# A change to a kernel

A Trainium2 kernel in raw Bass. Each change is traced through the code before it is run; then its result is given, and at the end why.

## The kernel

This version passes the check below. Parts that the changes do not touch are left out, as marked.

~~~python
from contextlib import ExitStack
# ... lines 2 to 7 stand in the diff
ALU = mybir.AluOpType
ACT = mybir.ActivationFunctionType
AX = mybir.AxisListType
P = 128
NB, S, D = 4, 512, 256
H, HD = 16, 16
SC = 64
T = NB * S
NT = T // P
QT = S // P
KD = D // P
NE, FF = 8, 1024
KF = FF // P
HG = 4
NU = H // HG
UNITS = NB * NU
# ... lines 24 to 29 stand in the diff
Q_PART = (0, 0, 1, 1, 0, 2)
K_PART = (0, 1, 0, 1, 2, 0)
ROWS = HD * len(Q_PART)
MROWS = ROWS + 3
# ... lines 34 to 40 stand in the diff
    ctx = ExitStack()
    KB = 1024
    BASE = 16512
    R_CONST = BASE
    R_Q = R_CONST + 11 * KB + 768
    R_K = R_Q + 64 * KB
    R_V = R_K + 64 * KB
    R_O = R_V + 16 * KB
# ... lines 49 to 51 left out
    place = {}
    def sb(name, cols, dt, region, rows=P):
        width = cols * (2 if dt == BF16 else 4)
        at = place.get(region, region)
        place[region] = at + (width + 31) // 32 * 32
        return nc.alloc_sbuf_tensor_at(name, [rows, cols], dt, offset=at)
    def sem(name):
        return ctx.enter_context(nc.semaphore(name))
    def ds(start, n):
        return slice(start, start + n) if isinstance(start, int) else bass.ds(start, n)
# ... lines 62 to 67 stand in the diff
    ltri = sb("ltri", P, BF16, R_CONST)
    onesb = sb("onesb", P, BF16, R_CONST)
# ... lines 70 to 72 left out
    numbers = sb("numbers", NSLOT, F32, R_CONST, 1)
# ... lines 74 to 84 left out
    more = sb("more", NE, F32, R_CONST)
# ... lines 86 to 93 left out
    wide = sb("wide", NSLOT * NE, F32, R_CONST, 1)
    wide2 = sb("wide2", NSLOT * NE, F32, R_CONST, 1)
# ... lines 96 to 109 stand in the diff
    vu = [None, None]
    for i in (1, 0):
        vu[i] = sb(f"vu{i}", QT * H * VW, F32, R_K)
    xTb = [sb(f"xTb{b}", KD * S, F32, R_K) for b in range(NB)]
    assert place[R_K] <= R_K + 32 * KB
    oT = sb("oT", NB * NU * S, F32, R_O)
    probs = [sb(f"probs{i}", S, F32, R_P) for i in range(8)]
    Y_REG = R_K + 48 * KB
# ... lines 118 to 124 stand in the diff
    place[LATE] = LATE
    wo_s = sb("wo_s", wn, F32, LATE)
# ... lines 127 to 139 left out
    place[X_REG] = X_REG
# ... lines 141 to 149 left out
    place[X_REG] = X_REG + 16 * KB
# ... lines 151 to 153 left out
    place[R_P] = R_P
    probs2 = [sb(f"probs2_{i}", S, F32, R_P) for i in range(8)]
    assert place[X_REG] <= LATE
    place[Y_REG] = Y_REG
    osb = [sb(f"osb{i}", D, F32, Y_REG) for i in range(2)]
    o2 = [sb(f"o2_{i}", D, F32, Y_REG) for i in range(2)]
    ybuf = [sb(f"ybuf{i}", D, F32, Y_REG) for i in range(QT)]
    xTs = sb("xTs", KD * S, F32, Y_REG)
    rec = [sb(f"rec{i}", H, F32, Y_REG) for i in range(2)]
    bst = [sb(f"bst{i}", 6, F32, Y_REG) for i in range(QT)]
    mv = sb("mv", 2 * QT, F32, Y_REG)
# ... lines 165 to 171 stand in the diff
    w1c = [sb(f"w1c{i}", KD * FF, F32, R_O) for i in range(2)]
    hidT = [sb(f"hidT{i}", FF, F32, R_O) for i in range(2)]
# ... lines 174 to 176 left out
    mt = sb("mt", 2 * NSLOT, F32, R_O)
# ... lines 178 to 184 left out
    ps = ctx.enter_context(nc.psum_tensor("ps", [P, 8, 512], F32))
# ... lines 186 to 190 left out
    s_w = [sem(f"w{n}_loaded") for n in "qkv"]
    s_pad = sem("pad_ready")
    s_padded = sem("metas_padded")
    s_late = sem("late_weights_loaded")
# ... lines 195 to 243 left out
    s_planned = sem("plan_ready")
    s_we = sem("expert_weights_loaded")
    s_mt = [sem(f"meta_loaded_{n}") for n in range(len(META_GROUPS))]
    s_g = [sem(f"x_gathered_{n}") for n in range(2)]
    s_tpx = sem("tile_x_turned")
# ... lines 249 to 255 stand in the diff
    s_fin = [sem(f"sums_loaded_{b}") for b in range(NB)]
    s_fs = sem("final_stats")
# ... lines 258 to 264 left out
    s_out = sem("output_stored")
    s_xT = [sem(f"xT_loaded_{b}") for b in range(NB)]
# ... lines 267 to 279 stand in the diff
    s_e = sem("scores_ready")
    s_exp = sem("probs_ready")
# ... lines 282 to 290 left out
    def max_slot(w, k):
        turned = w if k >= TURN_AT else max(w - 1, 0)
        return TILES * w + k + turned
# ... lines 294 to 310 stand in the diff
            for r in range(3):
# ... lines 312 to 323 stand in the diff
            sp.dma_start(xTb[b][:, :].rearrange("p (k n) -> p k n", k=KD),
                         xT.rearrange("(k p) n -> p k n", p=P)[:, :, b * S:(b + 1) * S]).then_inc(s_xT[b], 16)
        def load_w(w_s, w, s):
            sp.dma_start(w_s[:, :].rearrange("p (k n) -> p k n", k=KD), w.rearrange("(k p) n -> p k n", p=P)).then_inc(s, 16)
        load_w(wq_s, wqT, s_w[0])
        load_w(wk_s, wkT, s_w[1])
        load_w(wv_s, wvT, s_w[2])
        load_x(1)
        sp.wait_ge(s_pad, 1)
        sp.dma_start(metas.rearrange("(p a) c -> p (a c)", p=P), pad_meta[:, :]).then_inc(s_padded, 16)
        def load_residual(b):
# ... lines 335 to 345 stand in the diff
            for b_s, bias, rows in ((bv_s, xbv, SC), (bo_s, xbo, P)):
# ... lines 347 to 370 stand in the diff
        sp.wait_ge(s_k2st, 16)
        for g, r in enumerate(K_PART):
            sp.dma_start(k2st[HD * g:HD * g + HD, :].rearrange("d (h t) -> d h t", h=H),
                         scrk2[:, r].rearrange("(h d) t -> d h t", d=HD)).then_inc(s_k2, 16)
        for b in range(NB):
# ... lines 376 to 382 left out
            for g, r in enumerate(Q_PART):
                sp.dma_start(qst[HD * g:HD * g + HD, ds(b * H * S, H * S)].rearrange("d (h t) -> d h t", h=H),
# ... lines 385 to 417 stand in the diff
        for b in range(NB):
            sp.dma_start(xr_v[:, QT * b:QT * (b + 1), :], acc_v[:, QT * b:QT * (b + 1), :]).then_inc(s_fin[b], 16)
# ... lines 420 to 423 left out
    @block.gpsimd
    def _(pool):
# ... lines 426 to 435 stand in the diff
        pool.tensor_copy(identb[:, :], identf[:, :]).then_inc(s_ident, 1)
        def copy(to, of):
            v = one[0:of.shape[0], :]
            for _ in of.shape[2:]:
                v = v.unsqueeze(1)
            return pool.tensor_tensor(to, of, v.to_broadcast(list(of.shape)), ALU.mult)
# ... lines 442 to 453 stand in the diff
        def fill(ins):
            filled[0] += 1
# ... lines 456 to 474 left out
        def split_q2(b):
            pool.wait_ge(s_q2c[2], b + 1)
            p_v = parts2[:, :].rearrange("p (m r t) -> p m r t", m=KD, r=3)
            pool.tensor_tensor(p_v[:, :, 2, :], q2t[:, :].rearrange("p (m t) -> p m t", m=KD), p_v[:, :, 1, :],
                               ALU.subtract).then_inc(s_q2c[3], 1)
        pool.wait_ge(s_pv, NB * NU * QT)
# ... lines 481 to 530 left out
        def gather(t):
            for group, (lo, hi) in enumerate(META_GROUPS):
                if t == lo:
                    pool.wait_ge(s_mt[group], 16 * (hi - lo))
# ... lines 535 to 539 left out
        def scatter(t):
# ... lines 541 to 543 left out
            pool.indirect_dma_start(acc, bass.IndirectOffsetOnAxis(slot_meta(t, 0).bitcast(U32), 0),
                                    yw[t % 2][:, :], None, **checked(),
                                    compute_op=ALU.add).then_inc(s_sc, 16)
# ... lines 547 to 555 left out
        for b in range(NB):
            sl = slice(QT * b, QT * (b + 1))
# ... lines 558 to 560 left out
            pool.tensor_tensor(fmr[:, sl], fnm[:, sl], frs[:, sl], ALU.mult).then_inc(s_fm, 1)
    @block.scalar
# ... lines 563 to 596 stand in the diff
        def copy_xT(ph, b, pair):
            act.wait_ge(s_tp3[ph], 2 * b + pair + 1)
            act.activation(xTs[:, :].rearrange("p (k t) -> p k t", k=KD)[:, :, 2 * P * pair:2 * P * (pair + 1)],
                           ps[:, 6, :].rearrange("p (k t) -> p k t", k=KD), ACT.Copy).then_inc(s_xTs[ph], 1)
        q_v = parts2[:, :].rearrange("p (m r t) -> p m r t", m=KD, r=3)
        q2t_v = q2t[:, :].rearrange("p (m t) -> p m t", m=KD)
        def q2_out(b, m):
            act.wait_ge(s_q2, 2 * b + m + 1)
            act.wait_ge(s_q2c[3], b)
            act.activation(q2t[:, m * S:(m + 1) * S], ps[:, 7 - m, :], ACT.Identity, bias=bq4_s[:, m:m + 1],
                           scale=SCALE).then_inc(s_q2t, 1)
        def q2_part1(b):
            act.wait_ge(s_q2t, 2 * b + 2)
            act.wait_ge(s_q2st, 16 * b)
            act.activation(q_v[:, :, 0, :], q2t_v, ACT.Copy).then_inc(s_q2c[0], 1)
        def q2_part2(b):
            act.wait_ge(s_q2c[1], b + 1)
            act.activation(q_v[:, :, 1, :], q2t_v, ACT.Copy).then_inc(s_q2c[2], 1)
# ... lines 615 to 635 left out
        def exps2(b):
            for h in range(H):
                act.wait_ge(s_e2, H * b + h + 1)
                if h % HG == 0 and not (isinstance(b, int) and h < 8):
                    act.wait_ge(s_pv2, NU * b + h // HG - 1)
# ... lines 641 to 666 left out
        def copy_xtT(t, j):
            act.wait_ge(s_tpx, t + 1)
            act.activation(xtT[j % 2][:, :], ps[:, 6, 0:D], ACT.Copy).then_inc(s_xtT, 1)
        def gelu(t, j):
            act.wait_ge(s_mm1, t + 1)
# ... lines 672 to 691 stand in the diff
            if t + 2 < NSLOT:
                copy_xtT(t + 2, t + 2)
        for n in range(NT - QT):
            act.wait_ge(s_fm, n // QT + 1)
            act.activation(xr[:, n * D:(n + 1) * D], xr[:, n * D:(n + 1) * D], ACT.Identity, bias=fmr[:, n:n + 1],
                           scale=frs[:, n:n + 1]).then_inc(s_fn, 1)
    @block.vector
    def _(dve):
        def row_max(w, k):
            n, (qt, i) = max_slot(w, k), divmod(k, HG)
            dve.wait_ge(s_mready, n + 1)
            dve.tensor_reduce(nmx[w % 2][:, QT * i + qt:QT * i + qt + 1], ps[:, n % 3, :], AX.X, ALU.max,
                              negate=True).then_inc(s_mfree, 1)
        def max_T(w):
# ... lines 706 to 713 stand in the diff
                row_max(w, k)
            if w > 0 and k == TURN_AT - 1 and w < UNITS:
# ... lines 716 to 734 stand in the diff
            dve.tensor_tensor(v2all[:, :].rearrange("p (b n) -> p b n", b=NB),
                              bank(0, 2)[0:SC, :].rearrange("p (b n) -> p b n", b=NB),
                              bv_s[:, :].unsqueeze(1).to_broadcast([SC, NB, D]), ALU.add).then_inc(s_v2, 1)
            dve.tensor_scalar(bq4_s[:, :], bq_s[:, :], SCALE, None, ALU.mult).then_inc(s_bq4, 1)
        def context_k():
            dve.wait_ge(s_c, 2)
            for m in range(KD):
                dve.tensor_scalar(k2t[:, m * NB * SC:(m + 1) * NB * SC], ps[:, 2, m * NB * SC:(m + 1) * NB * SC],
                                  bk_s[:, m:m + 1], None, ALU.add).then_inc(s_k2c[0], 1)
# ... lines 744 to 748 left out
            dve.tensor_tensor(k2t_v, k2t_v, k_v[:, :, 0, :], ALU.subtract).then_inc(s_k2c[2], 1)
            dve.wait_ge(s_k2c[2], 1)
            dve.tensor_copy(k_v[:, :, 1, :], k2t_v).then_inc(s_k2c[3], 1)
            dve.wait_ge(s_k2c[3], 1)
            dve.tensor_tensor(k_v[:, :, 2, :], k2t_v, k_v[:, :, 1, :], ALU.subtract).then_inc(s_k2c[4], 1)
# ... lines 754 to 770 stand in the diff
                context_k()
        o_out(UNITS - 1)
        def norm_o(ph, n):
            o_v = ps[:, n % 2, :].rearrange("p (h c) -> p h c", c=VW)
            dve.wait_ge(s_tp1[ph], n + 1)
            dve.reciprocal(rec[n % 2][:, :].unsqueeze(2), o_v[:, :, HD:HD + 1]).then_inc(s_rec[ph], 1)
            dve.wait_ge(s_rec[ph], n + 1)
            dve.tensor_tensor(osb[n % 2][:, :].rearrange("p (h d) -> p h d", d=HD), o_v[:, :, 0:HD],
                              rec[n % 2][:, :].unsqueeze(2).to_broadcast([P, H, HD]), ALU.mult).then_inc(s_on[ph], 1)
        def add_residual(ph, n):
# ... lines 781 to 784 left out
            dve.tensor_tensor(ybuf[t][:, :], ps[:, 4 + n % 2, 0:D], xr[:, n * D:(n + 1) * D], ALU.add).then_inc(s_y[ph], 1)
# ... lines 786 to 789 left out
            if t == QT - 1:
                dve.wait_ge(s_mv[ph], n + 1)
                dve.tensor_scalar(ve[:, :], mv[:, :].rearrange("p (t c) -> p t c", c=2)[:, :, 1], EPS, None,
                                  ALU.add).then_inc(s_ve[ph], 1)
        def normalise(ph, b):
            dve.wait_ge(s_rstd[ph], b + 1)
            for t in range(QT):
                n = QT * b + t
                dve.tensor_scalar(xr[:, n * D:(n + 1) * D], ybuf[t][:, :], mv[:, 2 * t:2 * t + 1], rstd[:, t:t + 1],
                                  ALU.subtract, ALU.mult).then_inc(s_xn[ph], 1)
# ... lines 800 to 841 left out
        def max2_T(b, at=6):
# ... lines 843 to 952 left out
        plan_step(dve.tensor_tensor(wt, numbers[:, :].unsqueeze(2).to_broadcast(tne),
                                    ends[:, :].unsqueeze(1).to_broadcast(tne), ALU.is_ge))
        plan_step(dve.tensor_reduce(planf[0][:, :], wt, AX.X, ALU.add))
        plan_step(dve.tensor_scalar(planf[0][:, :], planf[0][:, :], float(NE - 1), None, ALU.min))
        plan_step(dve.tensor_copy(plan[0][:, :], planf[0][:, :]))
        plan_step(dve.tensor_tensor(wt2, wt, spare[:, :].unsqueeze(1).to_broadcast(tne), ALU.mult))
        plan_step(dve.tensor_reduce(planf[1][:, :], wt2, AX.X, ALU.add))
# ... lines 960 to 980 stand in the diff
            sl = slice(QT * b, QT * (b + 1))
            dve.wait_ge(s_fin[b], 16)
# ... lines 983 to 989 left out
            dve.tensor_scalar(fve[:, sl], var, EPS, None, ALU.add).then_inc(s_fv, 1)
            dve.tensor_scalar(fnm[:, sl], mean, -1.0, None, ALU.mult).then_inc(s_fv, 1)
        dve.wait_ge(s_fm, NB)
        for n in range(NT - QT, NT):
            dve.tensor_scalar(xr[:, n * D:(n + 1) * D], xr[:, n * D:(n + 1) * D], frs[:, n:n + 1], fmr[:, n:n + 1],
                              ALU.mult, ALU.add).then_inc(s_fl, 1)
    @block.tensor
    def _(pe):
# ... lines 998 to 1009 stand in the diff
            pe.matmul(ps[0:TILES, n % 3, 0:P], nmx[w % 2][:, :], identf[:, :], start=True, stop=True).then_inc(s_mready, 1)
        def maxima(t):
            w, k = divmod(t, TILES)
            if w < UNITS:
                max_tile(w, k)
            if w > 0 and k == TURN_AT - 1 and w < UNITS:
# ... lines 1016 to 1059 stand in the diff
            if kt == 0:
                pe.wait_ge(s_oev, u)
            if u % NU == 0 and kt % 2 == 0:
                pe.wait_ge(s_vev, 2 * b + kt // 2 + 1)
            pe.wait_ge(s_exp, HG * (g + 1))
            for i in range(HG):
                at = (kt * H + u % NU * HG + i) * VW
                mm = pe.matmul(ps[VW * i:VW * (i + 1), 7, :], vu[b % 2][:, at:at + VW], probs[g % 2 * HG + i][:, :],
                               start=(kt == 0), stop=(kt == QT - 1))
            mm.then_inc(s_pv, 1)
        def context_v():
            pe.wait_ge(s_late, 16 * LATE_LOADS)
            pe.wait_ge(s_mfree, LAST_SLOT + 1)
            for b in range(NB):
                for k in range(KD):
                    mm = pe.matmul(ps[0:SC, b // 2, (b % 2) * D:(b % 2 + 1) * D],
                                   ctx_s[:, k * NB * SC + b * SC:k * NB * SC + (b + 1) * SC],
                                   xwv_s[:, k * D:(k + 1) * D], start=(k == 0), stop=(k == KD - 1))
            mm.then_inc(s_c, 1)
        def context_k():
            for m in range(KD):
                for k in range(KD):
# ... lines 1082 to 1104 stand in the diff
                context_k()
        pv(UNITS * QT - 1)
        pe.wait_ge(s_oev, UNITS)
        def turn_o(ph, n):
            if n >= 2:
                pe.wait_ge(s_on[ph], n - 1)
            for g in range(NU):
                mm = pe.transpose(ps[:, n % 2, g * P:(g + 1) * P],
                                  oT[:, (n // QT * NU + g) * S + n % QT * P:(n // QT * NU + g) * S + (n % QT + 1) * P],
                                  identf[:, :])
            mm.then_inc(s_tp1[ph], 1)
        def turn_back(ph, n):
# ... lines 1117 to 1119 left out
            for k in range(KD):
                mm = pe.transpose(ps[:, 2 + n % 2, k * P:(k + 1) * P], osb[n % 2][:, k * P:(k + 1) * P], identf[:, :])
            mm.then_inc(s_tp2[ph], 1)
        def out_proj(ph, n):
# ... lines 1124 to 1126 left out
            for k in range(KD):
                mm = pe.matmul(ps[:, 4 + n % 2, 0:D], o2[n % 2][:, k * P:(k + 1) * P],
                               (wo_s, xwo_s)[ph][:, k * D:(k + 1) * D], start=(k == 0), stop=(k == KD - 1))
            mm.then_inc(s_op[ph], 1)
        def turn_x(ph, b, pair):
# ... lines 1132 to 1134 left out
            for i in range(2):
                n = QT * b + 2 * pair + i
                for k in range(KD):
                    mm = pe.transpose(ps[:, 6, k * 2 * P + i * P:k * 2 * P + (i + 1) * P],
# ... lines 1139 to 1150 left out
        def q2_proj(b, m):
            pe.wait_ge(s_xTs[0], 2 * b + 2)
            pe.wait_ge(s_q2t, 2 * b)
            for k in range(KD):
                mm = pe.matmul(ps[:, 7 - m, :], xwq_s[:, k * D + m * P:k * D + (m + 1) * P],
# ... lines 1156 to 1163 left out
        def max2_tile(b, t):
# ... lines 1165 to 1167 left out
            for h in range(H):
                mm = pe.matmul(ps[:, slot + h // 8, (h % 8) * SC:(h % 8 + 1) * SC],
# ... lines 1170 to 1172 left out
        def max2_turn(b, at=6):
            pe.wait_ge(s_m2p, b + 1)
            pe.wait_ge(s_m2c, b)
            for g in range(2):
                mm = pe.transpose(ps[:, at, :].bitcast(BF16)[0:3 * 8 * QT, g * P:(g + 1) * P],
# ... lines 1178 to 1184 left out
        def pv2(b, g):
            pe.wait_ge(s_exp2, H * b + HG * (g + 1))
            pe.wait_ge(s_oev2, NU * b + g + 1)
            for h in range(HG * g, HG * (g + 1)):
                mm = pe.matmul(ps[VW * (h % HG):VW * (h % HG + 1), 7, :], v2u[:, h * VW:(h + 1) * VW],
# ... lines 1190 to 1242 left out
        def logits(b, tiles):
# ... lines 1244 to 1246 left out
            for t in tiles:
                for k in range(KD):
                    mm = pe.matmul(ps[:, 7, t * NE:(t + 1) * NE], xTs[:, k * S + t * P:k * S + (t + 1) * P],
                                   rw_s[:, k * NE:(k + 1) * NE], start=(k == 0), stop=(k == KD - 1))
            if tiles[-1] == QT - 1:
                mm.then_inc(s_lg, 1)
        def positions(b):
            pe.wait_ge(s_rt, RT * b + SEL_STEP)
            at = 64
# ... lines 1256 to 1259 left out
            pe.matmul(ps[:, 7, at:at + QT * NE].rearrange("p (t e) -> p t e", e=NE), onesb[:, :],
                      base[:, :].unsqueeze(1).to_broadcast([P, QT, NE]), start=False, stop=True).then_inc(s_pos, 1)
        pe.wait_ge(s_fill, FILLED)
        pe.wait_ge(s_oev2, NB * NU + 1)
# ... lines 1264 to 1270 left out
        def turn_tile(t, j, turn):
            pe.wait_ge(s_g[j % 2], 16 * (turn + 1))
            if not (isinstance(t, int) and t == 0):
                pe.wait_ge(s_xtT, t)
# ... lines 1275 to 1283 stand in the diff
            for f in range(KF):
                for k in range(KD):
                    mm = pe.matmul(ps[:, 2 * (j % 2) + f // 4, f % 4 * P:(f % 4 + 1) * P],
                                   w1c[j % 2][:, k * FF + f * P:k * FF + (f + 1) * P], xtT[j % 2][:, k * P:(k + 1) * P],
                                   start=(k == 0), stop=(k == KD - 1))
            mm.then_inc(s_mm1, 1)
        def expert_out(t, j):
            e = pe.value_load(plan[0][0:1, ds(t, 1)], min_val=0, max_val=NE - 1)
            pe.wait_ge(s_h, t + 1)
            if not (isinstance(t, int) and t < 2):
# ... lines 1294 to 1311 stand in the diff
        with pe.Fori(1, NSLOT // 4) as i:
            for j in range(4):
                tile(4 * i + j, j, i)
        for t in range(NSLOT // 4 * 4, NSLOT):
            tile(t, t % 4, t // 4)
    ctx.close()
def kernel(x, ctx_1024, L0_attn_w_q, L0_attn_w_k, L0_attn_w_v, L0_attn_w_o, L0_xattn_wq, L0_xattn_bq, L0_xattn_wk,
# ... lines 1319 to 1323 left out
    rows = x.reshape(T, D)
# ... lines 1325 to 1341 left out
~~~

## The check

Each version is built for the chip and then run in the instruction-level simulator with its race detector on. The run must end, and the outputs must be finite and agree with the reference within bounds. A version can fail by a data race, a semaphore race, a deadlock, NaN or inf, wrong values, a read of memory that it has not written, or a refusal by the build. The simulator fills memory that was never written with NaN and refuses most reads of bytes that still belong to an earlier tile. The race detector takes semaphore waits and drains, with what follows from them, as order. Queue order serves between TensorE's matmuls and transposes, except in the row-tile case below; on another engine it does not order a compute instruction's write after an earlier compute instruction's read, whatever the distance. It also counts as data races, when nothing orders them, two engines on one PSUM bank and 32-partition quadrant, reads included; two matmuls from different row tiles of one tiling mode into one bank and quadrant; and two Pool instructions in which different Q7 cores both read or both write the same 16 partitions, the cores being counted from each operand's start partition. A wait on an engine's compute instruction covers its earlier compute instructions. Most reads of SBUF or PSUM bytes last written under another tensor's name are refused, padding included.

## Change 1, to the kernel above

~~~diff
--- before.py
+++ after.py
@@ -2,6 +2,7 @@
 import concourse.bass as bass
 from concourse import mybir
 F32 = mybir.dt.float32
+F32R = mybir.dt.float32r
 BF16 = mybir.dt.bfloat16
 I32 = mybir.dt.int32
 U32 = mybir.dt.uint32
@@ -24,6 +25,9 @@
 TILES = HG * QT
 LEAD = 26
 TURN_AT = 3
+HIGHS = 2 * HD
+MAX_ROWS = 2
+PROJECTIONS = ("q0", "k0", "q1", "k1", "v0", "q2", "k2", "v1", "q3", "k3")
 VW = 32
 SCALE = HD ** -0.5
 EPS = 1e-5
@@ -34,7 +38,7 @@
 CAP = T // P
 NSLOT = (2 * T) // P + NE - 1
 PAD_BLOCK = NE * CAP
-META_GROUPS = ((0, 4), (4, 8), (8, NSLOT))
+META_GROUPS = tuple((t, min(t + 4, NSLOT)) for t in range(0, NSLOT, 4))
 NO_TOKEN = 2 * T
 def decoder_layer(nc, x, xT, ctxT, wqT, wkT, wvT, woT, xwq, xbq, xwk, xbk, xwv, xbv, xwo, xbo,
                   rwT, w1T, w2T, out):
@@ -62,6 +66,7 @@
     identf = sb("identf", P, F32, R_CONST)
     identb = sb("identb", P, BF16, R_CONST)
     onesrc = sb("onesrc", 512, BF16, R_CONST, 3)
+    onesr = sb("onesr", S // HG, F32, R_CONST, HG)
     one = sb("one", 1, F32, R_CONST)
     ahead = sb("ahead", 3, F32, R_CONST)
     halves = sb("halves", NT, F32, R_CONST)
@@ -96,14 +101,15 @@
     planf = [sb(f"planf{i}", NSLOT, F32, R_CONST, 1) for i in range(3)]
     plan = [sb(f"plan{i}", NSLOT, I32, R_CONST, 1) for i in range(2)]
     nmx = [sb(f"nmx{i}", TILES, F32, R_CONST) for i in range(2)]
-    mT = [sb(f"mT{i}", P, F32, R_CONST, TILES) for i in range(2)]
+    mT_hi = [sb(f"mT_hi{i}", P, F32R, R_CONST, TILES) for i in range(2)]
+    mT_lo = [sb(f"mT_lo{i}", P, F32R, R_CONST, TILES) for i in range(2)]
     halfsum = sb("halfsum", 2 * HG, F32, R_CONST)
-    own = sb("own", 2, F32, R_CONST)
-    own_q = sb("own_q", 2, F32, R_CONST)
-    spare_row = sb("spare_row", 2, F32, R_CONST)
+    half = sb("half", 2, F32, R_CONST)
+    sign = sb("sign", 1, F32, R_CONST)
+    not_low = sb("not_low", 1, F32, R_CONST)
+    quarter = sb("quarter", 1, F32, R_CONST)
     assert place[R_CONST] <= R_Q
-    qm = [sb(f"qm{u}", S, F32, R_Q) for u in range(UNITS)]
-    km = [sb(f"km{u}", S, F32, R_Q) for u in range(UNITS)]
+    qa, qb, ka, kb = ([sb(f"{n}{i}", S, F32R, R_Q) for i in range(2 * NU)] for n in ("qa", "qb", "ka", "kb"))
     assert place[R_Q] <= R_K
     place[R_Q] = R_Q
     qst = sb("qst", NB * H * S, BF16, R_Q, MROWS)
@@ -118,7 +124,9 @@
     wq_s = sb("wq_s", KD * D, F32, Y_REG)
     wk_s = sb("wk_s", KD * D, F32, Y_REG)
     wv_s = sb("wv_s", KD * D, F32, Y_REG)
-    wvu = sb("wvu", KD * D, F32, Y_REG)
+    wqd = sb("wqd", KD * NU * P, F32, Y_REG)
+    wkd = sb("wkd", KD * NU * P, F32, Y_REG)
+    assert place[Y_REG] <= R_V
     wn = D * KD
     xr = sb("xr", NT * D, F32, R_V)
     LATE = R_K + 32 * KB
@@ -165,7 +173,7 @@
     ve = sb("ve", QT, F32, Y_REG)
     rstd = sb("rstd", QT, F32, Y_REG)
     assert place[Y_REG] <= R_K + 64 * KB
-    EW = KD * FF + KF * D
+    EW = KF * D
     place[R_Q] = R_Q
     wexp = sb("wexp", NE * EW, F32, R_Q)
     place[R_O] = R_O
@@ -249,7 +257,7 @@
     s_xtT = sem("tile_x_copied")
     s_mm1 = sem("hidden_ready")
     s_h = sem("gelu_ready")
-    s_w1c = [sem(f"w1_copied_{k}") for k in range(KD)]
+    s_w1c = [sem(f"w1_loaded_{k}") for k in range(2)]
     s_mm2 = sem("expert_out_ready")
     s_yw = sem("weighted_out_ready")
     s_sc = sem("outputs_added")
@@ -267,13 +275,18 @@
     s_ident = sem("ident_ready")
     s_const = sem("const_ready")
     s_half = sem("half_sums_ready")
-    s_own = sem("row_masks_ready")
-    s_wvu = sem("wv_columns_by_unit")
+    s_sign = sem("row_signs_ready")
+    s_wd0 = sem("first_unit_columns_doubled")
+    s_wd = sem("other_columns_doubled")
     s_vones = sem("v_ones_set")
     s_proj = sem("proj_ready")
-    s_qev = sem("q_unit_ready")
-    s_kev = sem("k_unit_ready")
+    s_qb = sem("q_high_ready")
+    s_ka = sem("k_high_ready")
+    s_qa = sem("q_both_ready")
+    s_kb = sem("k_low_ready")
+    s_one = [sem(f"ones_rows_loaded_{u}") for u in range(NU)]
     s_vev = sem("v_half_ready")
+    s_mhi = sem("max_high_ready")
     s_mready = sem("max_scores_ready")
     s_mfree = sem("max_scores_used")
     s_mrow = [sem("max_rows_even_loaded"), sem("max_rows_odd_loaded")]
@@ -294,17 +307,23 @@
     def turn_slot(w):
         return TILES * (w + 1) + w + (TURN_AT if w + 1 < UNITS else 0)
     LAST_SLOT = turn_slot(UNITS - 1)
-    def max_row(j):
-        return HD if j == 0 else 0
-    def proj_bank(b, n):
-        return (6, 3, 4, 5, 7, 6)[n] if b == 0 else 6
-    LATE_LOADS = 2 * HG + 6 + 4
+    FIRST_BANKS = {"q0": 6, "k0": 3, "q1": 4, "k1": 5, "v0": 7, "q2": 3, "k2": 4, "v1": 6, "q3": 6, "k3": 6}
+    def proj_bank(b, name):
+        return FIRST_BANKS[name] if b == 0 else 6
+    def proj_number(b, name):
+        return len(PROJECTIONS) * b + PROJECTIONS.index(name)
+    LATE_LOADS = 1 + 6 + 4
     CONTEXT_V, CONTEXT_K = UNITS * TILES - 14, UNITS * TILES - 6
-    PROLOGUE = {1: 2, 3: 3, 6: 4, 9: 5}
-    PROJECTED_AT = {3 + 8 * n: n for n in range(6)}
-    def projection_at(e):
-        b, at = e // (NU * TILES) + 1, e % (NU * TILES) - 4
-        return (b, PROJECTED_AT[at]) if b < NB and at in PROJECTED_AT else None
+    PROLOGUE = {1: "q1", 4: "k1", 8: "v0", 12: "q2", 16: "k2"}
+    FIRST_BATCH_AT = {2: "v1", 6: "q3", 11: "k3"}
+    NEXT_BATCH_AT = {3: "q0", 9: "k0", 17: "q1", 23: "k1", 29: "v0", 35: "q2", 41: "k2", 47: "v1", 53: "q3", 59: "k3"}
+    def projections_at(e):
+        b, at = divmod(e, NU * TILES)
+        if b == 0 and at in FIRST_BATCH_AT:
+            return ((0, FIRST_BATCH_AT[at]),)
+        if b + 1 < NB and at in NEXT_BATCH_AT:
+            return ((b + 1, NEXT_BATCH_AT[at]),)
+        return ()
     def max2_rows(queue, b):
         queue.wait_ge(s_m2c, b + 1)
         for hh in range(2):
@@ -312,12 +331,6 @@
                 queue.dma_start(qst[ROWS + r:ROWS + r + 1, ds(b * H * S + hh * H * S // 2, H * S // 2)]
                              .rearrange("p (a t) -> p a t", t=P),
                              mT2[8 * QT * r:8 * QT * (r + 1), hh * P:(hh + 1) * P]).then_inc(s_m2l, 16)
-    def copy_w1(engine, copy, t, j, k):
-        e = engine.value_load(plan[0][0:1, ds(t, 1)], min_val=0, max_val=NE - 1)
-        engine.wait_ge(s_we, 32 * (e + 1))
-        if not (isinstance(t, int) and t < 2):
-            engine.wait_ge(s_mm1, t - 1)
-        copy(w1c[j % 2][:, k * FF:(k + 1) * FF], wexp[:, ds(e * EW + k * FF, FF)]).then_inc(s_w1c[k], 1)
     @block.sync
     def _(sp):
         def load_x(b):
@@ -335,11 +348,6 @@
             sl = slice(QT * b, QT * (b + 1))
             sp.dma_start(xr[:, :].rearrange("p (n d) -> p n d", d=D)[:, sl, :],
                          x.rearrange("(n p) d -> p n d", p=P)[:, sl, :]).then_inc(s_xr[b], 16)
-        def load_wo(j):
-            for i in range(HG):
-                at = 2 * HD * i + HD * j
-                sp.dma_start(wo_s[HG * HD * j + HD * i:HG * HD * j + HD * (i + 1), :].rearrange("d (k n) -> d k n", k=KD),
-                             woT.rearrange("(k r) n -> r k n", r=P)[at:at + HD, :, :]).then_inc(s_late, 16)
         def load_biases():
             for b_s, bias in ((bq_s, xbq), (bk_s, xbk)):
                 sp.dma_start(b_s[:, :], bias[:, :]).then_inc(s_late, 16)
@@ -347,24 +355,33 @@
                 sp.dma_start(b_s[:, :], bias.unsqueeze(0).to_broadcast([rows, D])).then_inc(s_late, 16)
         def load_ones():
             sp.wait_ge(s_const, 1)
-            sp.wait_ge(s_vev, 2 * NB)
+            sp.wait_ge(s_proj, len(PROJECTIONS) * NB)
             sp.dma_start(k2st[ROWS:MROWS, :].rearrange("p (a b) -> p a b", b=512),
                          onesrc[:, :].unsqueeze(1).to_broadcast([3, H * NB * SC // 512, 512])).then_inc(s_k2, 16)
+        def ones_rows(u):
+            sp.wait_ge(s_kb, u + 1)
+            for r in range(HD, HD + MAX_ROWS):
+                sp.dma_start(kb[u % (2 * NU)][r:P:HIGHS, :].bitcast(F32).rearrange("p (a t) -> p a t", a=HG),
+                             onesr[:, :].unsqueeze(1).to_broadcast([HG, HG, S // HG])).then_inc(s_one[u % NU], 16)
         def max_rows(w):
             sp.wait_ge(s_mfree, turn_slot(w) + 1)
-            r = max_row(w % 2)
-            for i in range(HG):
-                sp.dma_start(qm[w][2 * HD * i + r:2 * HD * i + r + 1, :].rearrange("p (a t) -> p a t", t=P),
-                             mT[w % 2][QT * i:QT * (i + 1), :]).then_inc(s_mrow[w % 2], 16)
-        BEHIND_ROWS = {0: lambda: load_x(2), 1: lambda: load_x(3), 2: lambda: load_wo(0), 3: lambda: load_wo(1),
+            for r, m in ((HD, mT_hi), (HD + 1, mT_lo)):
+                for i in range(HG):
+                    sp.dma_start(qb[w % (2 * NU)][HIGHS * i + r:HIGHS * i + r + 1, :].bitcast(F32).rearrange("p (a t) -> p a t", t=P),
+                                 m[w % 2][QT * i:QT * (i + 1), :].bitcast(F32)).then_inc(s_mrow[w % 2], 16)
+        BEHIND_ROWS = {0: lambda: load_x(2), 1: lambda: load_x(3), 2: lambda: load_w(wo_s, woT, s_late),
                        4: lambda: load_w(xwk_s, xwk, s_late), 5: lambda: load_w(xwv_s, xwv, s_late),
                        6: lambda: load_w(ctx_s, ctxT, s_late), 7: lambda: load_w(xwq_s, xwq, s_late),
                        8: lambda: load_w(xwo_s, xwo, s_late), 9: lambda: load_w(rw_s, rwT, s_late), 10: load_biases,
                        11: lambda: load_residual(0), 12: lambda: load_residual(1), 13: lambda: load_residual(2),
                        14: lambda: load_residual(3), 15: load_ones}
+        ones_rows(0)
         for w in range(UNITS):
+            if w + 1 < UNITS:
+                ones_rows(w + 1)
             max_rows(w)
-            BEHIND_ROWS[w]()
+            if w in BEHIND_ROWS:
+                BEHIND_ROWS[w]()
         sp.wait_ge(s_k2c[4], 1)
         sp.dma_start(scrk2.rearrange("(m p) r t -> p m (r t)", p=P),
                      k2parts[:, :].rearrange("p (m a) -> p m a", m=KD)).then_inc(s_k2st, 16)
@@ -385,33 +402,42 @@
                              scr2[ds(b, 1), :, r].rearrange("b (h d) t -> d (b h) t", d=HD)).then_inc(s_q2l, 16)
         def load_expert(e):
             if e > 0:
-                sp.wait_ge(s_we, 32 * e)
-            sp.dma_start(wexp[:, ds(e * EW, KD * FF)].rearrange("p (k f) -> p k f", k=KD),
-                         w1T[ds(e, 1)].rearrange("e (k p) f -> p (e k) f", p=P)).then_inc(s_we, 16)
-            sp.dma_start(wexp[:, ds(e * EW + KD * FF, KF * D)].rearrange("p (k n) -> p k n", k=KF),
+                sp.wait_ge(s_we, 16 * e)
+            sp.dma_start(wexp[:, ds(e * EW, KF * D)].rearrange("p (k n) -> p k n", k=KF),
                          w2T[ds(e, 1)].rearrange("e (k p) n -> p (e k) n", p=P)).then_inc(s_we, 16)
         for b in range(NB - 1):
             max2_rows(sp, b + 1)
             sp.wait_ge(s_pv2, QT * (b + 1))
             load_expert(b)
         sp.wait_ge(s_pv2, QT * NB)
-        for e in range(NB - 1, NE - 2):
+        for e in range(NB - 1, NE):
             load_expert(e)
         sp.wait_ge(s_pos, NB)
         sp.wait_ge(s_x2[0], 16 * NB)
         sp.wait_ge(s_x2[1], 16 * NB)
-        load_expert(NE - 2)
+        def load_w1(t, j):
+            e = sp.value_load(plan[0][0:1, ds(t, 1)], min_val=0, max_val=NE - 1)
+            if not (isinstance(t, int) and t < 2):
+                sp.wait_ge(s_mm1, t - 1)
+            sp.dma_start(w1c[j % 2][:, :].rearrange("p (k f) -> p k f", k=KD),
+                         w1T[ds(e, 1)].rearrange("e (k p) f -> p (e k) f", p=P)).then_inc(s_w1c[j % 2], 16)
         sp.wait_ge(s_planned, 1)
+        load_w1(0, 0)
         for i in range(2):
             sp.wait_ge(s_disp[i], 16 * NT)
         def load_meta(t, group):
             row = sp.value_load(plan[1][0:1, ds(t, 1)], min_val=0, max_val=PAD_BLOCK * P)
             sp.dma_start(mt[:, 2 * t:2 * t + 2], metas[ds(row, P), :]).then_inc(s_mt[group], 16)
-        for group, (lo, hi) in enumerate(META_GROUPS):
-            for t in range(lo, hi):
+        def load_metas(group):
+            for t in range(*META_GROUPS[group]):
                 load_meta(t, group)
-            if group == 0:
-                load_expert(NE - 1)
+        load_metas(0)
+        load_w1(1, 1)
+        load_metas(1)
+        for t in range(2, NSLOT):
+            load_w1(t, t)
+            if t % 4 == 2 and t // 4 + 2 < len(META_GROUPS):
+                load_metas(t // 4 + 2)
         sp.wait_ge(s_sc, 16 * NSLOT)
         acc_v, out_v = (a.rearrange("(n p) d -> p n d", p=P) for a in (acc, out))
         xr_v = xr[:, :].rearrange("p (n d) -> p n d", d=D)
@@ -426,10 +452,12 @@
         pool.memset(identf[:, :], 0.0).then_inc(s_ident, 1)
         pool.memset(onesrc[:, :], 1.0).then_inc(s_const, 1)
         pool.memset(one[:, :], 1.0).then_inc(s_const, 1)
+        pool.memset(quarter[:, :], SCALE).then_inc(s_const, 1)
+        pool.memset(onesr[:, :], 1.0).then_inc(s_const, 1)
         pool.memset(ahead[:, 1:2], 0.0).then_inc(s_oev2, 1)
         pool.memset(ahead[:, 2:3], 0.0).then_inc(s_const, 1)
         pool.wait_ge(s_ident, 1)
-        pool.wait_ge(s_const, 2)
+        pool.wait_ge(s_const, 4)
         pool.affine_select(out=identf[:, :], in_=identf[:, :], compare_op=ALU.not_equal, fill=1.0, base=0,
                            pattern=[[-1, P]], channel_multiplier=1).then_inc(s_ident, 1)
         pool.wait_ge(s_ident, 2)
@@ -442,12 +470,13 @@
         pad_v = pad_meta[:, :].rearrange("p (a c) -> p a c", c=2)
         pool.memset(pad_v[:, :, 1], 0.0)
         pool.memset(pad_v[:, :, 0].bitcast(I32), NO_TOKEN).then_inc(s_pad, 1)
-        pool.wait_ge(s_w[2], 16)
-        for k in range(KD):
-            for m in range(KD):
-                at = k * D + m * P
-                copy(wvu[:, at:at + P].rearrange("p (j i d) -> p j i d", j=2, d=HD),
-                     wv_s[:, at:at + P].rearrange("p (i j d) -> p j i d", j=2, d=HD)).then_inc(s_wvu, 1)
+        for n, (w_s, wd) in enumerate(((wq_s, wqd), (wk_s, wkd))):
+            pool.wait_ge(s_w[n], 16)
+            for k in range(KD):
+                v = w_s[:, k * D + HG * HD:(k + 1) * D].rearrange("p (h d) -> p h d", d=HD).unsqueeze(2).to_broadcast([P, H - HG, 2, HD])
+                pool.tensor_tensor(wd[:, k * NU * P + P:(k + 1) * NU * P].rearrange("p (h r d) -> p h r d", r=2, d=HD), v,
+                                   (quarter, one)[n][:, :].unsqueeze(1).unsqueeze(1).to_broadcast([P, H - HG, 2, HD]),
+                                   ALU.mult).then_inc(s_wd, 1)
         for i in range(2):
             pool.memset(vu[i][:, :], 1.0).then_inc(s_vones, 1)
         filled = [0]
@@ -563,34 +592,34 @@
     def _(act):
         act.dma_start(xTb[0][:, :].rearrange("p (k n) -> p k n", k=KD),
                       xT.rearrange("(k p) n -> p k n", p=P)[:, :, 0:S]).then_inc(s_xT[0], 16)
-        def q_units(b, m):
-            act.wait_ge(s_proj, 6 * b + 2 * m + 1)
-            for j in range(2):
-                act.activation(qm[NU * b + 2 * m + j][:, :], ps[:, proj_bank(b, 2 * m), :], ACT.Identity,
-                               scale=own_q[:, j:j + 1]).then_inc(s_qev, 1)
-        def v_units(b, half):
-            act.wait_ge(s_proj, 6 * b + 4 + half + 1)
+        def q_high(b, u, name):
+            act.wait_ge(s_proj, proj_number(b, name) + 1)
+            act.activation(qb[(NU * b + u) % (2 * NU)][:, :], ps[:, proj_bank(b, name), :], ACT.Copy).then_inc(s_qb, 1)
+        def k_high(b, u, name):
+            act.wait_ge(s_proj, proj_number(b, name) + 1)
+            act.activation(ka[(NU * b + u) % (2 * NU)][:, :], ps[:, proj_bank(b, name), :], ACT.Identity,
+                           scale=sign[:, 0:1]).then_inc(s_ka, 1)
+        def v_units(b, half, name):
+            act.wait_ge(s_proj, proj_number(b, name) + 1)
+            if b == 0 and half == 0:
+                act.wait_ge(s_vones, 2)
             if half == 0 and b >= 2:
                 act.wait_ge(s_pv, NU * QT * (b - 1))
             act.activation(vu[b % 2][:, :].rearrange("p (t h c) -> p t h c", t=QT, c=VW)[:, 2 * half:2 * half + 2, :, 0:HD],
-                           ps[:, proj_bank(b, 4 + half), :].rearrange("p (t h d) -> p t h d", t=2, d=HD),
+                           ps[:, proj_bank(b, name), :].rearrange("p (t h d) -> p t h d", t=2, d=HD),
                            ACT.Copy).then_inc(s_vev, 1)
-        def evict(b, n):
-            if n in (0, 2):
-                q_units(b, n // 2)
-            if n >= 4:
-                v_units(b, n - 4)
-        act.wait_ge(s_own, 3)
-        act.wait_ge(s_vones, 2)
-        for n in range(6):
-            evict(0, n)
+        def evict(b, name):
+            {"q": q_high, "k": k_high, "v": v_units}[name[0]](b, int(name[1]), name)
+        act.wait_ge(s_sign, 2)
+        for name in ("q0", "k0", *PROLOGUE.values()):
+            evict(0, name)
         for e in range(UNITS * TILES):
             act.wait_ge(s_e, e + 1)
             if e % HG == 0 and e >= 8:
                 act.wait_ge(s_pv, e // HG - 1)
             act.activation(probs[e % 8][:, :], ps[:, 3 + e % 3, :], ACT.Exp).then_inc(s_exp, 1)
-            if projection_at(e):
-                evict(*projection_at(e))
+            for b, name in projections_at(e):
+                evict(b, name)
         def copy_o2(ph, n):
             act.wait_ge(s_tp2[ph], n + 1)
             act.activation(o2[n % 2][:, :], ps[:, 2 + n % 2, 0:D], ACT.Copy).then_inc(s_o2[ph], 1)
@@ -672,20 +701,13 @@
             if not (isinstance(t, int) and t < 2):
                 act.wait_ge(s_mm2, t - 1)
             act.activation(hidT[j % 2][:, :], bank(2 * (j % 2), 2), ACT.Gelu).then_inc(s_h, 1)
-        def w1_half(t, j):
-            copy_w1(act, lambda to, of: act.activation(to, of, ACT.Copy), t, j, 1)
-        act.wait_ge(s_planned, 1)
-        w1_half(0, 0)
-        w1_half(1, 1)
         copy_xtT(0, 0)
         gelu(0, 0)
         copy_xtT(1, 1)
-        w1_half(2, 2)
         with act.Fori(0, NSLOT // 4) as i:
             for j in range(4):
                 gelu(4 * i + j + 1, j + 1)
                 copy_xtT(4 * i + j + 2, j + 2)
-                w1_half(4 * i + j + 3, j + 3)
         for t in range(NSLOT // 4 * 4, NSLOT):
             if t + 1 < NSLOT:
                 gelu(t + 1, t + 1)
@@ -706,8 +728,10 @@
             n = turn_slot(w)
             dve.wait_ge(s_mready, n + 1)
             if w >= 2:
-                dve.wait_ge(s_mrow[w % 2], 16 * HG * (w // 2))
-            dve.tensor_copy(mT[w % 2][:, :], ps[0:TILES, n % 3, 0:P]).then_inc(s_mfree, 1)
+                dve.wait_ge(s_mrow[w % 2], 16 * HG * MAX_ROWS * (w // 2))
+            dve.tensor_copy(mT_hi[w % 2][:, :], ps[0:TILES, n % 3, 0:P]).then_inc(s_mhi, 1)
+            dve.wait_ge(s_mhi, w + 1)
+            dve.tensor_tensor(mT_lo[w % 2][:, :], ps[0:TILES, n % 3, 0:P], mT_hi[w % 2][:, :], ALU.subtract).then_inc(s_mfree, 1)
         def maxima(t):
             w, k = divmod(t, TILES)
             if w < UNITS:
@@ -716,19 +740,33 @@
                 max_T(w - 1)
             if t == UNITS * TILES - 1:
                 max_T(w)
-        def k_units(b, m):
-            dve.wait_ge(s_proj, 6 * b + 2 * m + 2)
-            for j in range(2):
-                dve.tensor_scalar(km[NU * b + 2 * m + j][:, :], ps[:, proj_bank(b, 2 * m + 1), :], own[:, j:j + 1],
-                                  spare_row[:, 1 - j:2 - j], ALU.mult, ALU.add).then_inc(s_kev, 1)
-        dve.wait_ge(s_ident, 2)
-        dve.tensor_reduce(halfsum[:, :], identf[:, :].rearrange("p (a d) -> p a d", d=HD), AX.X, ALU.add).then_inc(s_half, 1)
-        dve.tensor_reduce(spare_row[:, :], identf[:, :].rearrange("p (i j d) -> p j i d", j=2, d=HD)[:, :, :, 0], AX.X,
-                          ALU.add).then_inc(s_own, 1)
-        dve.wait_ge(s_half, 1)
-        dve.tensor_reduce(own[:, :], halfsum[:, :].rearrange("p (i j) -> p j i", j=2), AX.X, ALU.add).then_inc(s_own, 1)
-        dve.wait_ge(s_own, 2)
-        dve.tensor_scalar(own_q[:, :], own[:, :], SCALE, None, ALU.mult).then_inc(s_own, 1)
+        def q_both(b, u, name):
+            n = NU * b + u
+            dve.wait_ge(s_qb, n + 1)
+            dve.scalar_tensor_tensor(out=qa[n % (2 * NU)][:, :], in0=ps[:, proj_bank(b, name), :], scalar=not_low[:, 0:1],
+                                     in1=qb[n % (2 * NU)][:, :], op0=ALU.mult, op1=ALU.add).then_inc(s_qa, 1)
+        def k_low(b, u, name):
+            n = NU * b + u
+            dve.wait_ge(s_ka, n + 1)
+            dve.tensor_tensor(kb[n % (2 * NU)][:, :], ps[:, proj_bank(b, name), :], ka[n % (2 * NU)][:, :],
+                              ALU.subtract).then_inc(s_kb, 1)
+        def evict(b, name):
+            if name[0] in "qk":
+                {"q": q_both, "k": k_low}[name[0]](b, int(name[1]), name)
+        for n, (w_s, wd) in enumerate(((wq_s, wqd), (wk_s, wkd))):
+            dve.wait_ge(s_w[n], 16)
+            for k in range(KD):
+                v = w_s[:, k * D:k * D + HG * HD].rearrange("p (h d) -> p h d", d=HD).unsqueeze(2).to_broadcast([P, HG, 2, HD])
+                dve.tensor_scalar(wd[:, k * NU * P:k * NU * P + P].rearrange("p (h r d) -> p h r d", r=2, d=HD), v,
+                                  (SCALE, 1.0)[n], None, ALU.mult).then_inc(s_wd0, 1)
+            if n == 0:
+                dve.wait_ge(s_ident, 2)
+                dve.tensor_reduce(halfsum[:, :], identf[:, :].rearrange("p (a d) -> p a d", d=HD), AX.X, ALU.add).then_inc(s_half, 1)
+                dve.wait_ge(s_half, 1)
+                dve.tensor_reduce(half[:, :], halfsum[:, :].rearrange("p (i j) -> p j i", j=2), AX.X, ALU.add).then_inc(s_half, 1)
+                dve.wait_ge(s_half, 2)
+                dve.tensor_tensor(sign[:, :], half[:, 0:1], half[:, 1:2], ALU.subtract).then_inc(s_sign, 1)
+                dve.tensor_scalar(not_low[:, :], half[:, 1:2], -1.0, None, ALU.mult).then_inc(s_sign, 1)
         def context_v():
             dve.wait_ge(s_c, 1)
             dve.wait_ge(s_late, 16 * LATE_LOADS)
@@ -754,17 +792,19 @@
         def o_out(u):
             dve.wait_ge(s_pv, QT * (u + 1))
             dve.tensor_copy(oT[:, u * S:(u + 1) * S], ps[:, 7, :]).then_inc(s_oev, 1)
-        k_units(0, 0)
+        dve.wait_ge(s_sign, 2)
+        evict(0, "q0")
+        evict(0, "k0")
         for t in range(LEAD):
             maxima(t)
-            if t == 3:
-                k_units(0, 1)
+            if t in PROLOGUE:
+                evict(0, PROLOGUE[t])
         for e in range(UNITS * TILES):
             maxima(e + LEAD)
             if e % TILES == 1 and e >= TILES:
                 o_out(e // TILES - 1)
-            if projection_at(e) and projection_at(e)[1] in (1, 3):
-                k_units(projection_at(e)[0], projection_at(e)[1] // 2)
+            for b, name in projections_at(e):
+                evict(b, name)
             if e == CONTEXT_V:
                 context_v()
             if e == CONTEXT_K:
@@ -960,21 +1000,15 @@
         plan_step(dve.tensor_tensor(planf[1][:, :], planf[1][:, :], numbers[:, :], ALU.add))
         plan_step(dve.tensor_scalar(planf[2][:, :], planf[1][:, :], float(PAD_BLOCK), float(P), ALU.min, ALU.mult))
         dve.tensor_copy(plan[1][:, :], planf[2][:, :]).then_inc(s_planned, 1)
-        def w1_half(t, j):
-            copy_w1(dve, dve.tensor_copy, t, j, 0)
         def weigh(t):
             dve.wait_ge(s_mm2, t + 1)
             if t >= 2:
                 dve.wait_ge(s_sc, 16 * (t - 1))
             dve.tensor_scalar(yw[t % 2][:, :], ps[:, 4 + t % 2, 0:D], slot_meta(t, 1), None, ALU.mult).then_inc(s_yw, 1)
         dve.wait_ge(s_planned, 1)
-        w1_half(0, 0)
-        w1_half(1, 1)
         for group, (lo, hi) in enumerate(META_GROUPS):
             dve.wait_ge(s_mt[group], 16 * (hi - lo))
             for t in range(lo, hi):
-                if t + 2 < NSLOT:
-                    w1_half(t + 2, t)
                 weigh(t)
         for b in range(NB):
             tiles = range(QT * b, QT * (b + 1))
@@ -998,12 +1032,14 @@
         def max_tile(w, k):
             n, (qt, i) = max_slot(w, k), divmod(k, HG)
             if k == 0:
-                pe.wait_ge(s_qev, w + 1)
-                pe.wait_ge(s_kev, w + 1)
+                pe.wait_ge(s_qa, w + 1)
+                pe.wait_ge(s_kb, w + 1)
             if n >= 3:
                 pe.wait_ge(s_mfree, n - 2)
-            rows = slice(2 * HD * i, 2 * HD * (i + 1))
-            pe.matmul(ps[:, n % 3, :], qm[w][rows, qt * P:(qt + 1) * P], km[w][rows, :], start=True, stop=True).then_inc(s_mready, 1)
+            u, both, highs = w % (2 * NU), slice(HIGHS * i, HIGHS * (i + 1)), slice(HIGHS * i, HIGHS * i + HD)
+            pe.matmul(ps[:, n % 3, :], qa[u][both, qt * P:(qt + 1) * P], ka[u][both, :], start=True, stop=False)
+            pe.matmul(ps[:, n % 3, :], qb[u][highs, qt * P:(qt + 1) * P], kb[u][highs, :], start=False,
+                      stop=True).then_inc(s_mready, 1)
         def max_turn(w):
             n = turn_slot(w)
             pe.wait_ge(s_mfree, max(max_slot(w, TILES - 1) + 1, n - 2))
@@ -1016,44 +1052,41 @@
                 max_turn(w - 1)
             if t == UNITS * TILES - 1:
                 max_turn(w)
-        def project(b, n):
-            at = proj_bank(b, n)
+        def project(b, name):
+            at, n, i = proj_bank(b, name), PROJECTIONS.index(name), int(name[1])
             if n == 0:
                 pe.wait_ge(s_xT[b], 16)
-                if b > 0:
-                    pe.wait_ge(s_vev, 2 * b)
-            elif b > 0 and n in (1, 3):
-                pe.wait_ge(s_qev, NU * b + n + 1)
-            elif b > 0 and n in (2, 4):
-                pe.wait_ge(s_kev, NU * b + n)
-            elif b > 0 and n == 5:
-                pe.wait_ge(s_vev, 2 * b + 1)
-            elif n == 5:
-                pe.wait_ge(s_qev, 2)
-            if n < 4:
-                w_s, m = (wq_s, wk_s)[n % 2], n // 2
-                if b == 0 and m == 0:
-                    pe.wait_ge(s_w[n % 2], 16)
+            if b > 0 or name in ("q2", "k2", "v1", "q3", "k3"):
+                before = {"q2": "k0", "k2": "q1", "v1": "q0"}.get(name) if b == 0 else None
+                before = before or PROJECTIONS[n - 1]
+                s, per = {"q": (s_qa, NU), "k": (s_kb, NU), "v": (s_vev, 2)}[before[0]]
+                pe.wait_ge(s, per * (b if n > 0 else b - 1) + int(before[1]) + 1)
+            if name[0] in "qk":
+                wd = (wqd, wkd)[name[0] == "k"]
+                if b == 0:
+                    pe.wait_ge(*((s_wd0, 2 * KD if name == "k0" else KD) if i == 0 else (s_wd, 2 * KD)))
                 for k in range(KD):
-                    mm = pe.matmul(ps[:, at, :], w_s[:, k * D + m * P:k * D + (m + 1) * P],
+                    mm = pe.matmul(ps[:, at, :], wd[:, (k * NU + i) * P:(k * NU + i + 1) * P],
                                    xTb[b][:, k * S:(k + 1) * S], start=(k == 0), stop=(k == KD - 1))
             else:
-                if b == 0 and n == 4:
-                    pe.wait_ge(s_wvu, KD * KD)
-                for i in range(2):
-                    t = 2 * (n - 4) + i
+                if b == 0:
+                    pe.wait_ge(s_w[2], 16)
+                for t in range(2):
                     for k in range(KD):
-                        mm = pe.matmul(ps[:, at, i * D:(i + 1) * D], xTb[b][:, k * S + t * P:k * S + (t + 1) * P],
-                                       wvu[:, k * D:(k + 1) * D], start=(k == 0), stop=(k == KD - 1))
+                        mm = pe.matmul(ps[:, at, t * D:(t + 1) * D], xTb[b][:, k * S + (2 * i + t) * P:k * S + (2 * i + t + 1) * P],
+                                       wv_s[:, k * D:(k + 1) * D], start=(k == 0), stop=(k == KD - 1))
             mm.then_inc(s_proj, 1)
         def exp_tile(e):
             u, (kt, i) = e // TILES, divmod(e % TILES, HG)
             if e % TILES == 0:
-                pe.wait_ge(s_mrow[u % 2], 16 * HG * (u // 2 + 1))
+                pe.wait_ge(s_mrow[u % 2], 16 * HG * MAX_ROWS * (u // 2 + 1))
+                pe.wait_ge(s_one[u % NU], 16 * MAX_ROWS * (u // NU + 1))
             if e >= 3:
                 pe.wait_ge(s_exp, e - 2)
-            rows = slice(2 * HD * i, 2 * HD * (i + 1))
-            pe.matmul(ps[:, 3 + e % 3, :], km[u][rows, kt * P:(kt + 1) * P], qm[u][rows, :], start=True, stop=True).then_inc(s_e, 1)
+            w, both, more = u % (2 * NU), slice(HIGHS * i, HIGHS * (i + 1)), slice(HIGHS * i, HIGHS * i + HD + MAX_ROWS)
+            pe.matmul(ps[:, 3 + e % 3, :], ka[w][both, kt * P:(kt + 1) * P], qa[w][both, :], start=True, stop=False)
+            pe.matmul(ps[:, 3 + e % 3, :], kb[w][more, kt * P:(kt + 1) * P], qb[w][more, :], start=False,
+                      stop=True).then_inc(s_e, 1)
         def pv(g):
             u, kt = divmod(g, QT)
             b = u // NU
@@ -1082,23 +1115,23 @@
                     mm = pe.matmul(ps[:, 2, m * NB * SC:(m + 1) * NB * SC], xwk_s[:, k * D + m * P:k * D + (m + 1) * P],
                                    ctx_s[:, k * NB * SC:(k + 1) * NB * SC], start=(k == 0), stop=(k == KD - 1))
             mm.then_inc(s_c, 1)
-        project(0, 0)
-        project(0, 1)
+        project(0, "q0")
+        project(0, "k0")
         pe.wait_ge(s_ident, 3)
         for t in range(LEAD):
             maxima(t)
             if t in PROLOGUE:
                 project(0, PROLOGUE[t])
-        pe.wait_ge(s_qev, NU)
-        pe.wait_ge(s_kev, NU)
-        pe.wait_ge(s_vev, 2)
+        pe.wait_ge(s_qa, 3)
+        pe.wait_ge(s_kb, 3)
+        pe.wait_ge(s_vev, 1)
         for e in range(UNITS * TILES):
             exp_tile(e)
             maxima(e + LEAD)
             if e % HG == 1 and e >= HG:
                 pv(e // HG - 1)
-            if projection_at(e):
-                project(*projection_at(e))
+            for b, name in projections_at(e):
+                project(b, name)
             if e == CONTEXT_V:
                 context_v()
             if e == CONTEXT_K:
@@ -1275,9 +1308,8 @@
             for k in range(KD):
                 mm = pe.transpose(ps[:, 6, k * P:(k + 1) * P], xt[j % 2][:, k * P:(k + 1) * P], identf[:, :])
             mm.then_inc(s_tpx, 1)
-        def hidden(t, j):
-            for k in range(KD):
-                pe.wait_ge(s_w1c[k], t + 1)
+        def hidden(t, j, turn):
+            pe.wait_ge(s_w1c[j % 2], 16 * (turn + 1))
             pe.wait_ge(s_xtT, t + 1)
             if not (isinstance(t, int) and t < 2):
                 pe.wait_ge(s_h, t - 1)
@@ -1294,18 +1326,19 @@
                 pe.wait_ge(s_yw, t - 1)
             for f in range(KF):
                 mm = pe.matmul(ps[:, 4 + j % 2, 0:D], hidT[j % 2][:, f * P:(f + 1) * P],
-                               wexp[:, ds(e * EW + KD * FF + f * D, D)], start=(f == 0), stop=(f == KF - 1))
+                               wexp[:, ds(e * EW + f * D, D)], start=(f == 0), stop=(f == KF - 1))
             mm.then_inc(s_mm2, 1)
         def tile(t, j, i):
             last = isinstance(t, int)
             if not (last and t + 1 >= NSLOT):
-                hidden(t + 1, j + 1)
+                hidden(t + 1, j + 1, 2 * i + (j + 1) // 2)
             if not (last and t + 2 >= NSLOT):
                 turn_tile(t + 2, j, 2 * i + j // 2 + 1)
             expert_out(t, j)
         pe.wait_ge(s_planned, 1)
+        pe.wait_ge(s_we, 16 * NE)
         turn_tile(0, 0, 0)
-        hidden(0, 0)
+        hidden(0, 0, 0)
         turn_tile(1, 1, 0)
         for j in range(4):
             tile(j, j, 0)
~~~

### Trace

1. Hunks in order.
- Header: `F32R`; `HIGHS` = 32, `MAX_ROWS` = 2; projections named; `META_GROUPS` in fours over NSLOT = 4096/128 + 7 = 39, giving ten groups.
- Constants: `onesr`, `mT_hi`, `mT_lo`, `half`, `sign`, `not_low`, `quarter` replace `mT`, `own`, `own_q`, `spare_row`.
- R_Q: rings `qa`, `qb`, `ka`, `kb`, eight tiles each. Y_REG: `wqd`, `wkd` replace `wvu`. `EW` = 2048.
- Semaphores: `s_qa/s_qb/s_ka/s_kb`, `s_wd0/s_wd`, `s_sign`, `s_one[4]`, `s_mhi`, `s_w1c[2]`.
- Schedule: `FIRST_BANKS`, `PROLOGUE`, `projections_at`.
- SP: ones rows, two max rows, one `wo` load, w2-only experts, w1 streamed by DMA.
- Pool and DVE: doubled weights. ACT and DVE: split evictions. PE: two matmuls per score tile, named projections, w1 waits.

2. Spaces. R_Q: 4 × 8 × 2048 B = 65536 = 64 KB, exactly R_K − R_Q. Y_REG: 3 × 2048 + 2 × 4096 = 14336 B, under 16384. `wexp`: 8 × 8192 = 65536 B, which fits R_Q. R_CONST grows by 1024 (max tiles) + 512 (`onesr`) + 32 = 1568 B against 12032. Printed tiles: identf 512, identb 256, onesrc 1024, onesr 512, one/ahead/halves 128, ltri/onesb 512, numbers 160, more 32, wide pair 2496, planf 480, plan 320, nmx 128, mT 2048, halfsum 32, four masks 128: 8768 B. That leaves 3264 B for the omitted lines, whose total cannot be formed. It stays a risk.

3. Arithmetic. Does the split give q·k? For a 32-row group, high rows have `sign` = 1 and `not_low` = 0; low rows have −1 and −1. `qb` = round(q). `qa` = qb on high rows and q_hi − q = −q_lo on low rows. `ka` = k_hi and −k_hi. `kb` high = k − k_hi = k_lo. The first matmul gives q_hi·k_hi + q_lo·k_hi, the second q_hi·k_lo. Only lo·lo is lost. In `exp_tile`, `more` has 18 rows: 16 products, and rows 16 and 17 of `kb` (ones) against `qb` (m_hi, m_lo). The negated maximum is added once. Correct.

4. Head order. `wd` column h·32 + r·16 + d takes w column h·16 + d; DVE fills heads 0 to 3, Pool heads 4 to 15. Unit u has heads 4u to 4u+3. `wv_s` is now unpermuted and `pv` takes `u % NU * HG + i`; `osb` comes out in natural order, matching the plain `load_w(wo_s, woT, s_late)`. `LATE_LOADS` = 1 + 6 + 4 = 11, and `BEHIND_ROWS` issues wo, xwk, xwv, ctx, xwq, xwo, rw and four biases: 11. Closed. SCALE and `quarter` are both 0.25.

5. Operand legality. `scalar_tensor_tensor` has one PSUM input, and its scalar is in SBUF. `k_low` and `mT_lo` likewise have one PSUM input. The Pool operands have three free dims and touch only SBUF. DMA endpoints are bitcast to F32 on both sides, so the cast that the Trainium skill page on DMA attaches to float32r (SWDGE only) does not arise. `kb[r:P:HIGHS]` steps partitions in dim 0 (16, 48, 80, 112), the dim that page allows. Matmul operands are both F32R. Whether the builder objects to F32R rows filled by an F32 DMA is unknown; the values are rounded or 1.0.

6. `onesr` before its first read: SP waits `s_kb`. Pool does `wait_ge(s_const, 4)` (onesrc, one, quarter, onesr) before `affine_select`, whose inc makes `s_ident` 2; DVE waits that before every `kb` write. Ordered.

7. PSUM in the prologue. k0 is in bank 3; q2 reuses it after `s_kb` ≥ 1. q1 is in bank 4; k2 waits `s_qa` ≥ 2. v1 in bank 6 waits `s_qa` ≥ 1; q3 waits `s_vev` ≥ 2; k3 waits `s_qa` ≥ 4. Batch 1 q0 waits `s_kb` ≥ 4·0 + 3 + 1 = 4. Middle: b = 2, v0 waits `s_kb` ≥ 10; q2 waits `s_vev` ≥ 5. Exp banks 3, 4, 5 and pv bank 7 open after `s_qa` 3, `s_kb` 3, `s_vev` 1, which cover q2, k2, k1, v0. ACT and DVE share a bank, but `q_both` waits `s_qb` and `k_low` waits `s_ka`, so no reads collide.

8. Row tiles. Both matmuls of a score tile start at 32i with K = 32 and 16 or 18, the same row tile, so TensorE order holds and start=False adds. The next user of the bank has another i, but waits `s_mfree` n − 2 or `s_exp` e − 2, which cover the earlier group in that bank.

9. Ring reuse. Unit 8 writes slot 0 from project(2, q0) at e = 67; exp tiles of unit 0 ended at e = 15, and `s_proj` covers them. PE had waited `s_mrow` and `s_one` for unit 0, so its row DMAs are ordered too. `q_both` reads rows 16 and 17 of `qb` before `max_rows`, since the turn's `s_mfree` comes after it on DVE. `max_tile` reads only rows 0 to 15 of `qb` and `kb`, so the row DMAs do not touch its bytes.

10. Progress. Can `ones_rows(w+1)` hold up `max_rows(w)`? w = 2 needs k3 from e = 11, and exp unit 2 starts at 32. w = 7 needs unit 8's k at e = 73, against 112. w = 14 needs unit 15's k at 128 + 59 = 187, against 224. Maxima lead: unit 2 starts at t = 32 (e = 6), k2 done at t = 16; unit 3 at e = 22, k3 at 11; unit 7 at e = 86, k3 at 59. ACT order: exp(e), then the evictions of e; PE projects only after exp_tile(e). v0 of batch 2 at e = 93 waits `s_pv` 16, posted at e = 65. No cycle.

11. Semaphore mixing. `max_rows(w)` adds 8 × 16 = 128; PE waits 128·(u//2 + 1). The next increments of that parity need turn u + 2, issued by PE at e = 16u + 24 (at e = 229 for u = 13), after unit u's wait. `s_one[u % 4]`: 32 per unit, and `ones_rows(u+4)` follows the same `max_rows(u+2)` wait. DVE's wait for w ≥ 2 is 128·(w//2), and `max_rows(w)` comes only after `max_T(w)`. Closed. `mT_lo` reads `mT_hi` after `s_mhi` w + 1, with the one `s_mfree` inc on the later instruction.

12. Expert phase. `load_expert(b)` takes 8 KB after `s_pv2` ≥ 4(b+1): experts 0 to 2 lie in qst bytes 0 to 24 KB, of batches 0 and 1. Expert 1 ends at 16 KB inside batch 0; expert 2 starts batch 1 after pv2 of batch 2. The rest wait for 16. PE waits `s_we` 128 once. `load_w1(t)` waits `s_mm1` ≥ t − 1, which covers hidden(t−2). PE waits 16·(t//2 + 1): t = 37 gets turn 18, t = 38 gets 2·9 + 1 = 19. Correct, and no increments mix.

13. Metadata. Groups 0 and 1 load first, group g at t = 4g − 6, group 9 at t = 30. The wait there is `s_mm1` ≥ 29 from tiles 0 to 28, whose groups are already loaded. No cycle. `w1c` lies over `oT`; `s_planned` follows the last batch's logits and so all output turns. ACT's removed `s_planned` wait is covered by `s_tpx`, since PE waits `s_planned`. SP now makes 78 `value_load`s; register handling is not shown.

14. `load_ones` waits `s_proj` ≥ 40, the new last projection. `k2st`'s placement is omitted; the count matches 10 × 4.

15. Forecast. No printed line leads to a fault. The riskiest new access is the DMA of max rows into `qb` beside DVE and PE, closed by `sp.wait_ge(s_mfree, turn_slot(w) + 1)`. What remains is the unseen R_CONST total and the builder's view of float32r. A pass is expected.

Verdict before the run: it passes the check (chance of passing: 70 in 100).

### Result

The version deadlocked.

~~~text
DeadlockException: Deadlock detected!
simulate(): machine quiescent with 47 timeline(s) still parked — deadlock:
  core 0 I-1745: parked on SemWait { wait: SyncWait { sync_type: semaphore, id: 245, ant_name: Some("pv_done"), wait_mode: sem_ge_imm, wait_value: Some(64), wait_reg: None }, receive_overhead_ns: 8 }
  core 0 I-2251: parked on SemWait { wait: SyncWait { sync_type: semaphore, id: 228, ant_name: Some("proj_ready"), wait_mode: sem_ge_imm, wait_value: Some(11), wait_reg: None }, receive_overhead_ns: 8 }
  core 0 I-267: parked on SemWait { wait: SyncWait { sync_type: semaphore, id: 240, ant_name: Some("max_scores_used"), wait_mode: sem_ge_imm, wait_value: Some(37), wait_reg: None }, receive_overhead_ns: 0 }
  core 0 I-3332: parked on SemWait { wait: SyncWait { sync_type: semaphore, id: 229, ant_name: Some("q_high_ready"), wait_mode: sem_ge_imm, wait_value: Some(5), wait_reg: None }, receive_overhead_ns: 7 }
[cut]
~~~

## Trying a fix

`proj_ready` 11 is ACT's wait in `q_high(1, 0, "q0")`; `q_high_ready` 5 is DVE's in `q_both` for the same projection; `max_scores_used` 37 fits SP's `max_rows(1)`, and `pv_done` 64 is Pool's. For b = 0, `projections_at` gives v1 at 2, q0 of batch 1 at 3, q3 at 6 and k3 at 11. At e = 3 PE has issued eight projections, and `project(1, "q0")` waits for `s_kb` >= 4, which k3 posts. PE can never reach e = 11; its own wait is in the cut part. `NEXT_BATCH_AT` also puts k0 at 9, the same slip. Issue order must match `PROJECTIONS`, on which `proj_number` rests. Moving q0 and k0 between 11 and 17 restores it for all engines; dropping the wait would leave the numbering wrong.

~~~diff
--- before.py
+++ after.py
@@ -317,5 +317,5 @@
     PROLOGUE = {1: "q1", 4: "k1", 8: "v0", 12: "q2", 16: "k2"}
     FIRST_BATCH_AT = {2: "v1", 6: "q3", 11: "k3"}
-    NEXT_BATCH_AT = {3: "q0", 9: "k0", 17: "q1", 23: "k1", 29: "v0", 35: "q2", 41: "k2", 47: "v1", 53: "q3", 59: "k3"}
+    NEXT_BATCH_AT = {13: "q0", 15: "k0", 17: "q1", 23: "k1", 29: "v0", 35: "q2", 41: "k2", 47: "v1", 53: "q3", 59: "k3"}
     def projections_at(e):
         b, at = divmod(e, NU * TILES)
~~~

Batch 0 now finishes with k3 at e = 11 before batch 1 starts at 13. Batch b + 1's maxima start at offset 38, after q0 and k0. `ones_rows(8)` needs k0 at 79, before exp unit 7 at 112. Ring slot 0 is rewritten at 77, after unit 0's last score tile. No space or count changes. The deadlock may have hidden a later fault in the float32r operands or in left-out placements such as `k2st`. Chance of passing: 77 in 100.

The patched version passed the check.

The run confirms that issuing batch 1's q0 and k0 after k3 ends the deadlock, and no second fault showed; the patched version was not run on a chip. The patch cures the fault. It gives up the wider spacing of q0 and k0, and for batches 2 and 3 too, where trips 3 and 9 overlap no other table. Another way would be to pull all of `FIRST_BATCH_AT` ahead of trip 3; that was not run.

## Why change 1 failed

The deciding rule comes from the code: TensorE meets a wait in program order, so any TensorE instruction on which that wait depends, directly or through another engine, must be issued earlier on that queue. Before the change, two direct calls and the `PROLOGUE` issued all six projections of batch 0 before the loop, which kept the batches in order. A chip would hang too (not run); the Trainium skill's page on hangs names an unsatisfiable set of semaphore waits as a cause.

The trace in hindsight. Step 10 went wrong, with "No cycle". It set k3 at e = 11 against the maxima of unit 3 at e = 22, but never against batch 1's q0. Step 7 had computed the very wait, "Batch 1 q0 waits `s_kb` ≥ 4·0 + 3 + 1 = 4", and treated it as settled without asking at which e it is met. It was assumed that all of batch 0 is projected before batch 1 begins.

That had held before the change; the new tables leave three projections of batch 0 for the loop. Listing loop trips 2, 3, 6, 9 and 11 in order from the two printed tables would have shown the inversion. Of the trips taken from `NEXT_BATCH_AT`, steps 9 and 10 tried only 59, 67, 73, 93 and 187, all after the last trip of `FIRST_BATCH_AT`, where the tables no longer overlap. Step 15's "No printed line leads to a fault" was therefore false as well; its pass rested on an untested first trip. The patched version leaves the trips of q1 onward as they were and moves those of q0 and k0.

To carry over. When a change moves work between a prologue and the schedule tables of a loop, merge them into one issue order per engine. Then check that no wait depends, directly or through other engines, on an instruction that comes after it on its own queue, at the first batch boundary above all.
